# Finer hand-off of the last group's sum-of-squares, scale and block output between ScalarE, GpSimd and VectorE, plus narrower GpSimd multiplies in the shared expert

A Trainium2 kernel in raw Bass, reviewed for correctness before it was run.

## The reference

~~~python
import numpy as np
import jax
import jax.numpy as jnp
def _softmax(x, axis=-1):
    return jax.nn.softmax(x, axis=axis)
def _gelu(x):
    return jax.nn.gelu(x, approximate=True)
def _silu(x):
    return jax.nn.silu(x)
def _sigmoid(x):
    return jax.nn.sigmoid(x)
def _layernorm(x, axis=-1, eps=1e-05):
    m = jnp.mean(x, axis=axis, keepdims=True)
    v = jnp.var(x, axis=axis, keepdims=True)
    return (x - m) / jnp.sqrt(v + eps)
def _scatter_add(tgt, idx, src, axis=0):
    return tgt.at[idx].add(src)
def _segment_sum(src, seg, n):
    return jax.ops.segment_sum(src, seg, n)
kernel_name = 'mk_seq_preln_d1_jaxref_r8_8492e7'
def setup_inputs(seed: int=0):
    np.random.seed(seed)
    _w = jnp.asarray
    def _L0_attn_setup():
        import jax, jax.numpy as jnp
        import numpy as np
        from jax import lax
        NUM_LEVELS = 2
        NUM_HEADS = 16
        LN_EPS = 1e-05
        ATTN_EPS = 1e-06
        def dwconv(x, filt):
            C = x.shape[-1]
            return lax.conv_general_dilated(x, filt[:, None, :], window_strides=(1,), padding='SAME', dimension_numbers=('NWC', 'WIO', 'NWC'), feature_group_count=C)
        def linear_attention(x, num_heads):
            B, N, C = x.shape
            d = C // num_heads
            h = x.reshape(B, N, num_heads, d)
            q = jax.nn.elu(h) + 1.0
            k = q
            v = h
            kv = jnp.einsum('bnhd,bnhe->bhde', k, v)
            z = k.sum(axis=1)
            num = jnp.einsum('bnhd,bhde->bnhe', q, kv)
            den = jnp.einsum('bnhd,bhd->bnh', q, z)[..., None] + ATTN_EPS
            return (num / den).reshape(B, N, C)
        def layer_norm(x, gamma, beta):
            mu = jnp.mean(x, axis=-1, keepdims=True)
            var = jnp.mean(jnp.square(x - mu), axis=-1, keepdims=True)
            return (x - mu) * lax.rsqrt(var + LN_EPS) * gamma + beta
        key = jax.random.key(seed)
        ks = jax.random.split(key, 7)
        B, S, C, K = (8, 512, 128, 4)
        x = jax.random.normal(ks[0], (B, S, C), dtype=jnp.float32)
        scale = 1.0 / np.sqrt(K)
        h_filter = jax.random.normal(ks[1], (K, C), dtype=jnp.float32) * scale
        g_filter = jax.random.normal(ks[2], (K, C), dtype=jnp.float32) * scale
        h_synth = jax.random.normal(ks[3], (K, C), dtype=jnp.float32) * scale
        g_synth = jax.random.normal(ks[4], (K, C), dtype=jnp.float32) * scale
        norm_gamma = jnp.ones((C,), dtype=jnp.float32)
        norm_beta = jnp.zeros((C,), dtype=jnp.float32)
        return {'x': x, 'h_filter': h_filter, 'g_filter': g_filter, 'h_synth': h_synth, 'g_synth': g_synth, 'norm_gamma': norm_gamma, 'norm_beta': norm_beta}
    _L0_attn_in = _L0_attn_setup()
    def _L0_ffn_setup():
        import jax, jax.numpy as jnp
        import numpy as np
        import math
        E = 16
        TOP_K = 2
        D = 128
        F = 512
        SH = 256
        key = jax.random.key(seed)
        ks = jax.random.split(key, 10)
        s = lambda k, shape, fan: jax.random.normal(k, shape, jnp.float32) / np.sqrt(fan)
        return {'x': jax.random.normal(ks[0], (32, 32, D), jnp.float32), 'gate_w': s(ks[1], (E, D), D), 'up_w': s(ks[2], (E, F, D), D), 'up_b': s(ks[3], (E, F), D), 'gw': s(ks[4], (E, F, D), D), 'gb': s(ks[5], (E, F), D), 'down_w': s(ks[6], (E, D, F), F), 'down_b': s(ks[7], (E, D), F), 'sh_gate_w': s(ks[8], (SH, D), D), 'sh_up_w': s(ks[9], (SH, D), D), 'sh_down_w': s(jax.random.fold_in(key, 11), (D, SH), SH)}
    _L0_ffn_in = _L0_ffn_setup()
    _d = {'L0_attn_x': _L0_attn_in['x'], 'L0_attn_h_filter': _L0_attn_in['h_filter'], 'L0_attn_g_filter': _L0_attn_in['g_filter'], 'L0_attn_h_synth': _L0_attn_in['h_synth'], 'L0_attn_g_synth': _L0_attn_in['g_synth'], 'L0_attn_norm_gamma': _L0_attn_in['norm_gamma'], 'L0_attn_norm_beta': _L0_attn_in['norm_beta'], 'L0_ffn_gate_w': _L0_ffn_in['gate_w'], 'L0_ffn_up_w': _L0_ffn_in['up_w'], 'L0_ffn_up_b': _L0_ffn_in['up_b'], 'L0_ffn_gw': _L0_ffn_in['gw'], 'L0_ffn_gb': _L0_ffn_in['gb'], 'L0_ffn_down_w': _L0_ffn_in['down_w'], 'L0_ffn_down_b': _L0_ffn_in['down_b'], 'L0_ffn_sh_gate_w': _L0_ffn_in['sh_gate_w'], 'L0_ffn_sh_up_w': _L0_ffn_in['sh_up_w'], 'L0_ffn_sh_down_w': _L0_ffn_in['sh_down_w']}
    _x0 = _d['L0_attn_x']
    _d['L0_attn_x'] = jax.random.normal(jax.random.fold_in(jax.random.key(seed), 1), (2, 1024, 128), dtype=_x0.dtype)
    del _x0
    return _d
def reference(L0_attn_x, L0_attn_h_filter, L0_attn_g_filter, L0_attn_h_synth, L0_attn_g_synth, L0_attn_norm_gamma, L0_attn_norm_beta, L0_ffn_gate_w, L0_ffn_up_w, L0_ffn_up_b, L0_ffn_gw, L0_ffn_gb, L0_ffn_down_w, L0_ffn_down_b, L0_ffn_sh_gate_w, L0_ffn_sh_up_w, L0_ffn_sh_down_w):
    def _L0_attn_ref(x, h_filter, g_filter, h_synth, g_synth, norm_gamma, norm_beta):
        import jax, jax.numpy as jnp
        import numpy as np
        from jax import lax
        NUM_LEVELS = 2
        NUM_HEADS = 16
        LN_EPS = 1e-05
        ATTN_EPS = 1e-06
        def dwconv(x, filt):
            C = x.shape[-1]
            return lax.conv_general_dilated(x, filt[:, None, :], window_strides=(1,), padding='SAME', dimension_numbers=('NWC', 'WIO', 'NWC'), feature_group_count=C)
        def linear_attention(x, num_heads):
            B, N, C = x.shape
            d = C // num_heads
            h = x.reshape(B, N, num_heads, d)
            q = jax.nn.elu(h) + 1.0
            k = q
            v = h
            kv = jnp.einsum('bnhd,bnhe->bhde', k, v)
            z = k.sum(axis=1)
            num = jnp.einsum('bnhd,bhde->bnhe', q, kv)
            den = jnp.einsum('bnhd,bhd->bnh', q, z)[..., None] + ATTN_EPS
            return (num / den).reshape(B, N, C)
        def layer_norm(x, gamma, beta):
            mu = jnp.mean(x, axis=-1, keepdims=True)
            var = jnp.mean(jnp.square(x - mu), axis=-1, keepdims=True)
            return (x - mu) * lax.rsqrt(var + LN_EPS) * gamma + beta
        low = x
        highs = []
        lens = []
        for _ in range(NUM_LEVELS):
            lens.append(low.shape[1])
            l = dwconv(low, h_filter)[:, ::2]
            h = dwconv(low, g_filter)[:, ::2]
            highs.append(h)
            low = l
        low = linear_attention(low, NUM_HEADS)
        for h, L in zip(reversed(highs), reversed(lens)):
            up_l = jnp.repeat(low, 2, axis=1)[:, :L]
            up_h = jnp.repeat(h, 2, axis=1)[:, :L]
            low = dwconv(up_l, h_synth) + dwconv(up_h, g_synth)
        return layer_norm(x + low, norm_gamma, norm_beta)
    def _L0_ffn_ref(x, gate_w, up_w, up_b, gw, gb, down_w, down_b, sh_gate_w, sh_up_w, sh_down_w):
        import jax, jax.numpy as jnp
        import numpy as np
        import math
        E = 16
        TOP_K = 2
        D = 128
        F = 512
        SH = 256
        B, S, Dm = x.shape
        h = x.reshape(-1, Dm)
        T = h.shape[0]
        scores = jax.nn.sigmoid(h @ gate_w.T)
        cap = math.ceil(T / E * TOP_K)
        topk_score, topk_ids = jax.lax.top_k(scores.T, cap)
        xin = h[topk_ids]
        up = jnp.einsum('ecd,efd->ecf', xin, up_w) + up_b[:, None, :]
        g = jnp.einsum('ecd,efd->ecf', xin, gw) + gb[:, None, :]
        eo = jax.nn.silu(g) * up
        eo = jnp.einsum('ecf,edf->ecd', eo, down_w) + down_b[:, None, :]
        flat = (eo * topk_score[..., None]).reshape(-1, Dm)
        out = jnp.zeros_like(h).at[topk_ids.reshape(-1)].add(flat)
        out = out.reshape(B, S, Dm)
        shared = jax.nn.silu(jnp.einsum('bsd,fd->bsf', x, sh_gate_w)) * jnp.einsum('bsd,fd->bsf', x, sh_up_w)
        shared = jnp.einsum('bsf,df->bsd', shared, sh_down_w)
        return out + shared
    x = L0_attn_x
    x = x + _L0_attn_ref(_layernorm(x, axis=-1), L0_attn_h_filter, L0_attn_g_filter, L0_attn_h_synth, L0_attn_g_synth, L0_attn_norm_gamma, L0_attn_norm_beta)
    x = x + _L0_ffn_ref(_layernorm(x, axis=-1), L0_ffn_gate_w, L0_ffn_up_w, L0_ffn_up_b, L0_ffn_gw, L0_ffn_gb, L0_ffn_down_w, L0_ffn_down_b, L0_ffn_sh_gate_w, L0_ffn_sh_up_w, L0_ffn_sh_down_w)
    return x
_drawn_inputs = setup_inputs
def setup_inputs(seed=0):
    import zlib
    import numpy as np
    out = dict(_drawn_inputs(seed))
    spreads = {'L0_attn_norm_gamma': (1.0, 0.2), 'L0_attn_norm_beta': (0.0, 0.1)}
    factors = {}
    for name, (base, spread) in spreads.items():
        noise = np.random.default_rng([zlib.crc32(name.encode()), seed]).standard_normal(out[name].shape)
        drawn = base * np.exp(spread * noise) if base else spread * noise
        out[name] = jnp.asarray(drawn.astype(out[name].dtype))
    for name, factor in factors.items():
        out[name] = (out[name] * factor).astype(out[name].dtype)
    return out
~~~

## The kernel before

This version passed the check below.

Parts that the change does not touch are left out, as marked.

~~~python
from contextlib import ExitStack
import concourse.bass as bass
from concourse import mybir
ALU = mybir.AluOpType
ACT = mybir.ActivationFunctionType
AX = mybir.AxisListType
F32 = mybir.dt.float32
F16 = mybir.dt.float16
BF16 = mybir.dt.bfloat16
I32 = mybir.dt.int32
U32 = mybir.dt.uint32
U16 = mybir.dt.uint16
P = 128
LN_EPS = 1e-5
ATTN_EPS = 1e-6
HEAD = 8
def wavelet_attention_moe(nc, x, packed, weights, shared, down_b, out):
    NB, SEQ, C = x.shape
    TOK = NB * SEQ
    E, _, KINDS, FT, _ = weights.shape
    SHT = shared.shape[1] // KINDS
    CAP = -(-TOK * 2 // E)
    BLK = TOK // 256
    BPB = BLK // NB
    NT = TOK // P
    N1, N2 = SEQ // 2, SEQ // 4
    ROW = C + E
    GBUF = 7
    CH = CAP // P
    BITS = 30
    AHEAD = 13
    BETWEEN = (2, 2, 2, 2, 2, 2, 2, 1, 1, 1, 1, 1, 0, 0, 0, 0)
    LOW = 16
    HI = 16
    ROUND16 = 1.5 * 2 ** 27
    h_rows = nc.dram_tensor("h_rows", [TOK, ROW], F32)
    ctx = ExitStack()
    with ctx:
        ctx.enter_context(nc.allow_low_precision(reason="exact integers"))
        def sb(name, shape, dt=F32):
            return ctx.enter_context(nc.sbuf_tensor(name, shape, dt))
        def sem(name):
            return ctx.enter_context(nc.semaphore(name))
        bank = [ctx.enter_context(nc.psum_tensor(f"bank{i}", [P, 512], F32)) for i in range(8)]
# ... lines 45 to 52 left out
        digit = sb("digit", [P, HI, 8], F16)
        half_pow = sb("half_pow", [P, NT])
        consts = sb("consts", [P, packed.shape[1]])
        taps = consts[:, 0:16]
        gate_wT = consts[:, 16:32]
        biasT = consts[:, 32:160].rearrange("p (k j e) -> p k j e", k=2, j=FT)
        gamma_bc = consts[:, 160:160 + C]
        beta_bc = consts[:, 160 + C:160 + 2 * C]
        kvz = sb("kvz", [P, NB, C + C // HEAD])
# ... lines 62 to 69 left out
        logits = sb("logits", [P, 256])
        x_tok = sb("x_tok", [P, NT, C])
        x1 = sb("x1", [P, NT, C])
        hrow = sb("hrow", [P, NT, ROW])
        hT = sb("hT", [P, NT, P])
        wT = sb("wT", [P, E, KINDS, FT, P])
        area = sb("area", [P, 2048 + 4 * 514 + 2 * 516 + 2 * 514 * 2 + 4 * 258])
        at = [0]
        def carve(n, base=None):
# ... lines 79 to 82 left out
            return a
        xn_tok = carve(2048, 0).rearrange("p (i c) -> p i c", i=NT)
        xp = carve(4 * 514).rearrange("p (r b n) -> p r b n", r=2, b=NB)
        l1p = carve(2 * 516).rearrange("p (b n) -> p b n", b=NB)
# ... lines 87 to 113 left out
        vT = flat_hrow[:, 512:512 + 4 * 132].rearrange("p (k c) -> p k c", k=4)
        down_b_bc = x_tok
        junk = sb("junk", [P, 3, 256], BF16)
        sgate = sb("sgate", [P, 2, 512])
        SGB = 1024 // CAP
        sgate_e = sgate[:, :, :].rearrange("p t n -> p (t n)").rearrange("p (s n) -> p s n", n=CAP)
        UP_BANKS = [bank[i] for i in (0, 1, 2, 6, 7)]
        def up_bank(q):
            return UP_BANKS[q % len(UP_BANKS)]
        slots = [bank[i][:, 0:256].rearrange("p (r e k) -> p r k e", r=2, k=BLK) for i in (5, 6)]
        def by_token(v):
            return v[:, :].rearrange("p (r k e) -> p r k e", r=2, k=BLK)
        stats = sb("stats", [P, NT, 6])
        mean_var = sb("mean_var", [P, NT, 2])
        var_eps = sb("var_eps", [P, NT])
        rstd = sb("rstd", [P, NT])
        sum_var = sb("sum_var", [P, NT])
        shift = sb("shift", [P, NT])
        cnt = sb("cnt", [P, 8], BF16)
        neg_half8 = sb("neg_half8", [P, P], BF16)
        below = sb("below", [P, 256], BF16)
        search = sb("search", [P, 16])
        sh_hid = sb("sh_hid", [P, 2, 2, 512])
        sh_up = sb("sh_up", [P, 2, 512])
        sh_down = sb("sh_down", [P, 512])
        diag_c = sh_hid[:, :, :, :].rearrange("p s t n -> p (s t n)")[:, 0:10 * P].rearrange("p (k c) -> p k c", k=10)
        squares = sh_down[:, :].rearrange("p (t c) -> p t c", t=4)
        itab = sb("itab", [P, 32])
# ... lines 142 to 152 left out
        s_rstd = sem("s_rstd")
        s_sq = sem("s_sq")
        s_sumrstd = sem("s_sumrstd")
        s_const = sem("s_const")
        s_shift = sem("s_shift")
# ... lines 158 to 173 left out
        s_stats = sem("s_stats")
        s_x1b = sem("s_x1b")
        s_hnv = sem("s_hnv")
        s_centre = sem("s_centre")
# ... lines 178 to 218 left out
        s_posT = sem("s_posT")
        s_slots = sem("s_slots")
        s_beta = sem("s_beta")
        s_hot = sem("s_hot")
        s_tab = sem("s_tab")
        s_itab = sem("s_itab")
        s_itT = sem("s_itT")
        s_itTe = sem("s_itTe")
        s_spread = sem("s_spread")
        s_rows = sem("s_rows")
        s_gath = [sem(f"s_gath{i}") for i in range(GBUF)]
        s_xsT = sem("s_xsT")
        s_xs = sem("s_xs")
        s_gu = sem("s_gu")
        s_sil = sem("s_sil")
        s_hid = sem("s_hid")
        s_dn = sem("s_dn")
        s_eb = sem("s_eb")
        s_eo = sem("s_eo")
        s_scat = sem("s_scat")
        s_dve = sem("s_dve")
        s_act = sem("s_act")
        x_v = x.rearrange("b (k p r) c -> p (b k) (r c)", p=P, r=2)
        out_v = out.rearrange("b (k p r) c -> p (b k) (r c)", p=P, r=2)
        out_rows = out.rearrange("b s c -> (b s) c")
        h_v = h_rows[:, :].rearrange("(k p r) c -> p k (r c)", p=P, r=2)
        PHASE = ((1, 0), (0, 1), (1, 1), (0, 2))
        TAPS = (((0, 0), (1, 1), (2, 2)), ((3, 1), (4, 2)))
        def tap_sum(f, k):
            return (taps[:, 8 + 4 * f:9 + 4 * f], comb[:, f, 2:3], taps[:, 11 + 4 * f:12 + 4 * f],
                    comb[:, f, 0:1], comb[:, f, 1:2])[k]
        NORMS = [("x", 0), ("x", 1), ("x1", 0), ("x1", 1), ("x1", 2), ("x1", 3)]
        def norm_no(kind, g):
            return NORMS.index((kind, g)) + 1
        def norm_tiles_of(n):
            kind, g = NORMS[n - 1]
            return tiles(g) if kind == "x" else group(g)
        LAST = NT // 4 - 1
        def group(g):
            return slice(4 * g, 4 * g + 4)
        def psum_t(i):
            return bank[i // 4][:, (i % 4) * P:(i % 4 + 1) * P]
        def tiles(b):
            return slice(b * NT // NB, (b + 1) * NT // NB)
        ROUNDS = [b for b in range(BITS - LOW - 2, -1, -2)] + [b for b in range(LOW - 2, -1, -2)]
        PERIOD = 5
        ODD_BANK = (bank[5], bank[4])
        ROUNDS_HIGH = (BITS - LOW) // 2
        def keys_of(r):
            return halves[:, 1, :] if r < ROUNDS_HIGH else both[:, :]
        block = ctx.enter_context(nc.Block())
        @block.sync
        def _(sp):
            def load_x(h):
                sp.dma_start(x_tok[:, 4 * h:4 * h + 4, :].rearrange("p (k r) c -> p k (r c)", r=2),
                             x_v[:, 2 * h:2 * h + 2, :]).then_inc(s_x[h], 16)
            load_x(0)
            load_x(1)
            sp.dma_start(consts[:, :], packed).then_inc(s_const, 16)
            load_x(2)
            load_x(3)
            sp.wait_ge(s_x[3], 16)
            sp.dma_start(sh_wT[:, :, :], shared).then_inc(s_shw, 16)
            for e in range(E):
                sp.dma_start(wT[:, e, :, :, :], weights[e]).then_inc(s_wT[e], 16)
            for b in range(NB):
                sp.wait_ge(s_hna, 2 + b)
                if b:
                    sp.wait_ge(s_hnv, 1)
                sp.wait_ge(s_hrow, 1)
                sp.dma_start(h_v[:, b * BPB:(b + 1) * BPB, :],
                             hrow[:, tiles(b), :].rearrange("p (k r) c -> p k (r c)", r=2)).then_inc(s_hstore, 16)
            sp.dma_start(down_b_bc[:, :, :].rearrange("p e c -> p (e c)"),
                         down_b.rearrange("e c -> (e c)").partition_broadcast(P)).then_inc(s_db_in, 16)
            for n in range(NT // 4):
                if n < LAST - 1:
                    sp.wait_ge(s_base, n + 1)
                else:
                    sp.wait_ge(s_lastbase, n - LAST + 2)
                sp.dma_start(out_v[:, 2 * n:2 * n + 2, :],
                             x1[:, 4 * n:4 * n + 4, :].rearrange("p (k r) c -> p k (r c)", r=2)).then_inc(s_store, 16)
            sp.wait_ge(s_hstore, 16 * NB)
            sp.wait_ge(s_store, 16 * (NT // 4))
            sp.wait_ge(s_scat, 16 * CH * E)
        @block.gpsimd
        def _(pool):
# ... lines 305 to 307 left out
                ins.then_inc(s_pool, 1)
                pool.wait_ge(s_pool, step[0])
            link(pool.memset(ident[:, :], 0.0))
            pool.affine_select(out=ident[:, :], in_=ident[:, :], compare_op=ALU.not_equal, fill=1.0, base=0,
                               pattern=[[-1, P]], channel_multiplier=1).then_inc(s_ident, 1)
            pool.memset(half_pow[:, :], -0.5)
            pool.memset(xp[:, :, :, 0:1], 0.0)
            pool.memset(xp[:, :, :, N1 + 1:N1 + 2], 0.0)
            pool.memset(l1p[:, :, 0:1], 0.0)
            pool.memset(l1p[:, :, N1 + 1:N1 + 4], 0.0)
            pool.memset(vT[:, :, C:C + 1], 1.0)
            for band, n in ((h1p, N1), (r1p, N1), (h2p, N2), (ap_, N2)):
                pool.memset(band[:, :, 0:1], 0.0)
                last = pool.memset(band[:, :, n + 1:n + 2], 0.0)
            last.then_inc(s_pad, 1)
            link(pool.memset(same8[:, :], 1.0))
            link(pool.affine_select(out=same8[:, :], in_=same8[:, :], compare_op=ALU.is_ge, fill=0.0, base=0,
                                    pattern=[[-8, 16], [0, 8]], channel_multiplier=1))
            link(pool.affine_select(out=same8[:, :], in_=same8[:, :], compare_op=ALU.is_ge, fill=0.0, base=7,
                                    pattern=[[8, 16], [0, 8]], channel_multiplier=-1))
            pool.tensor_copy(ident_h[:, :], ident[:, :])
            pool.tensor_copy(same8_bf[:, :], same8[:, :])
            pool.tensor_scalar(neg_half8[:, :], same8[:, :], -0.5, 0.0, ALU.mult, ALU.add)
            pool.memset(cnt[:, 4:6], 0.0)
            pool.memset(cnt[:, 6:7], float(P))
            pool.affine_select(out=earlier[:, :], in_=same8[:, :], compare_op=ALU.is_ge, fill=0.0, base=-1,
                               pattern=[[1, P]], channel_multiplier=-1)
            link(pool.memset(sel_lo[:, :], 1.0))
            link(pool.affine_select(out=sel_lo[:, :], in_=sel_lo[:, :], compare_op=ALU.is_ge, fill=0.0, base=0,
                                    pattern=[[1, P]], channel_multiplier=-8))
            link(pool.affine_select(out=sel_lo[:, :], in_=sel_lo[:, :], compare_op=ALU.is_ge, fill=0.0, base=7,
                                    pattern=[[-1, P]], channel_multiplier=8))
            pool.iota(digit[:, :, :], pattern=[[-1, HI], [0, 8]], base=-1, channel_multiplier=0,
                      allow_small_or_imprecise_dtypes=True)
            pool.iota(token_no[:, :], pattern=[[1, 2], [256, BLK], [0, E]], base=0, channel_multiplier=2,
                      allow_small_or_imprecise_dtypes=True).then_inc(s_masks, 1)
            def norm_scale(n):
                w = norm_tiles_of(n)
                pool.wait_ge(s_stats, n)
                pool.tensor_tensor(rstd[:, w], var_eps[:, w], half_pow[:, w], ALU.pow).then_inc(s_rstd, 1)
            def sum_scale(g):
                pool.wait_ge(s_sq, g + 1)
                link(pool.tensor_scalar(sum_var[:, group(g)], sum_var[:, group(g)], 1.0, LN_EPS, ALU.mult, ALU.add))
                pool.tensor_tensor(sum_var[:, group(g)], sum_var[:, group(g)], half_pow[:, group(g)],
                                   ALU.pow).then_inc(s_sumrstd, 1)
            norm_scale(norm_no("x", 0))
            norm_scale(norm_no("x", 1))
            pool.wait_ge(s_xna, NB)
            pool.wait_ge(s_r1v, 1)
            for i in range(8, 12):
                last = pool.tensor_tensor(x_tok[:, i, :], x_tok[:, i, :], beta_bc, ALU.add)
            last.then_inc(s_beta, 1)
            sum_scale(0)
            sum_scale(1)
            norm_scale(norm_no("x1", 0))
            sum_scale(2)
            norm_scale(norm_no("x1", 1))
            sum_scale(3)
            norm_scale(norm_no("x1", 2))
            norm_scale(norm_no("x1", 3))
            def shared_add(n):
                pool.wait_ge(s_shdn, n + 1)
                for k in range(4):
                    x1_k = x1[:, 4 * n + k, :]
                    last = pool.tensor_tensor(x1_k, sh_down[:, k * P:(k + 1) * P], x1_k, ALU.add)
                last.then_inc(s_base, 1)
            for n in range(LAST):
                for t in range(SHT):
                    pool.wait_ge(s_shsil, SHT * n + t + 1)
                    pool.wait_ge(s_shupe, SHT * n + t + 1)
                    if n >= 2:
                        pool.wait_ge(s_shout, n - 1)
                    for k in range(0, 512, P):
                        last = pool.tensor_tensor(sh_hid[:, n % 2, t, k:k + P], sh_up[:, t, k:k + P], sgate[:, t, k:k + P],
                                                  ALU.mult)
                    last.then_inc(s_shhid, 1)
                if n:
                    shared_add(n - 1)
            pool.wait_ge(s_itTe, 1)
            pool.memset(cnt[:, 7:8], 0.0)
            def gather(e, c):
                g, k = divmod(e, 8)
                if e % 8 == 0 and c == 0:
                    pool.wait_ge(s_rows, g + 1)
                if e >= GBUF and c == 0:
                    pool.wait_ge(s_eo, CH * (e - GBUF + 1))
                pool.indirect_dma_start(out=gath[:, e % GBUF, c, :], out_offset=None, in_=h_rows[:, :],
                                        in_offset=bass.IndirectOffsetOnAxis(ap=rows[:, g, c, k:k + 1], axis=0),
                                        ).then_inc(s_gath[e % GBUF], 16)
            def scatter(e):
                g, k = divmod(e, 8)
                if e == 0:
                    pool.wait_ge(s_store, 16 * (NT // 4))
                else:
                    pool.wait_ge(s_scat, 16 * CH * e)
                for c in range(CH):
                    pool.wait_ge(s_eo, CH * e + c + 1)
                    pool.indirect_dma_start(out=out_rows, in_=eo[:, e % 2, c, :], in_offset=None,
                                            out_offset=bass.IndirectOffsetOnAxis(ap=rows[:, g, c, k:k + 1], axis=0),
                                            compute_op=ALU.add).then_inc(s_scat, 16)
            pool.wait_ge(s_hstore, 16 * NB)
            for chunk in range(AHEAD):
                gather(*divmod(chunk, CH))
            chunk = AHEAD
            for e in range(E):
                scatter(e)
                for _ in range(BETWEEN[e]):
                    gather(*divmod(chunk, CH))
                    chunk += 1
        def weigh(act, e):
            act.wait_ge(s_eb, e + 1)
            for c in range(CH):
                act.activation(eo[:, e % 2, c, :], eo[:, e % 2, c, :], ACT.Copy,
                               scale=gath[:, e % GBUF, c, C + e:C + e + 1]).then_inc(s_eo, 1)
        @block.scalar
        def _(act):
# ... lines 424 to 432 left out
            def norm_x(b):
                act.wait_ge(s_shift, b + 1)
                norm_tiles(range(8 * b + 1, 8 * b + 8, 2), lambda i: xn_tok[:, i, :],
                           lambda i: x_tok[:, i, :]).then_inc(s_xna, 1)
            def keep_xp(b, r):
                act.wait_ge(s_xnT, 2 * b + r + 1)
                act.copy(xp[:, r, b, 1:N1 + 1], bank[2 * b + r][:, :]).then_inc(s_xp, 1)
            act.wait_ge(s_ident, 1)
            act.wait_ge(s_const, 16)
            diagonals(diag[:, 0:4, :], ident[:, :], [taps[:, 4 + k:5 + k] for k in range(4)])
            act.wait_ge(s_gcp, 1)
            act.copy(gate_cT[:, :], bank[6][:, 0:E]).then_inc(s_gc, 1)
            norm_x(0)
            act.wait_ge(s_pad, 1)
            keep_xp(0, 0)
            keep_xp(0, 1)
            norm_x(1)
            keep_xp(1, 0)
            keep_xp(1, 1)
            act.wait_ge(s_comb, 1)
            act.wait_ge(s_centre, 1)
            diagonals(diag_c[:, 5:10, :], centre[:, :], [tap_sum(1, k) for k in range(5)])
            act.wait_ge(s_h1, 1)
            act.copy(h1p[:, 0, 1:N1 + 1], bank[4][:, :]).then_inc(s_h1a, 1)
            diagonals(diag[:, 6:8, :], ident[:, :], [tap_sum(1, k) for k in (3, 4)])
            diagonals(diag[:, 4:6, :], ident[:, :], [tap_sum(0, k) for k in (3, 4)])
            act.wait_ge(s_l2, 1)
            act.activation(expf[:, :], l2f[:, :], ACT.Exp).then_inc(s_exp, 1)
            act.wait_ge(s_qvT, 1)
            act.copy(vT[:, :, 0:C], bank[6][:, :].rearrange("p (k c) -> p k c", k=4)).then_inc(s_vT, 1)
            act.wait_ge(s_qvT, 2)
            act.copy(kT[:, :], bank[7][:, :]).then_inc(s_kT, 1)
            diagonals(diag_c[:, 0:5, :], centre[:, :], [tap_sum(0, k) for k in range(5)])
            act.wait_ge(s_attnT, 2)
            act.copy(ap_[:, 1, 1:N2 + 1], bank[7][:, 0:N2]).then_inc(s_apa, 1)
            def keep_odd(b):
                act.wait_ge(s_up2, b + 1)
                act.copy(r1p[:, b, 2:N1 + 2:2], ODD_BANK[b][:, 0:N2]).then_inc(s_r1a, 1)
            keep_odd(0)
            def square_sum(g):
                act.wait_ge(s_up1, g + 1)
                if g:
                    act.wait_ge(s_sq, g)
                for i in range(4 * g, 4 * g + 4):
                    last = act.activation(squares[:, i % 4, :], psum_t(i), ACT.Square, scale=C ** -0.5, accum_out=sum_var[:, i:i + 1])
                last.then_inc(s_sq, 1)
            def features(those):
                act.wait_ge(s_shift, norm_no("x1", those[0] // 4))
                return norm_tiles(those, lambda i: hrow[:, i, 0:C], lambda i: x1[:, i, :])
            def keep_x1T(g):
                act.wait_ge(s_x1Tp, g + 1)
                act.copy(x1T[:, g % 2, :], bank[6 + g % 2][:, :]).then_inc(s_x1T, 1)
            def keep_hT(g):
                act.wait_ge(s_hTp, g + 1)
                act.copy(hT[:, group(g), :].rearrange("p i t -> p (i t)"), bank[6 + g % 2][:, :]).then_inc(s_hT, 1)
            keep_odd(1)
            square_sum(0)
            square_sum(1)
            square_sum(2)
            keep_x1T(0)
            features(range(4)).then_inc(s_hna, 1)
            square_sum(3)
            keep_x1T(1)
            features(range(4, 8)).then_inc(s_hna, 1)
            keep_x1T(2)
            keep_x1T(3)
            act.wait_ge(s_scT, 1)
            act.activation(score2[:, :].rearrange("p (t r) -> p r t", r=2), bank[5][:, 0:256].rearrange("p (r t) -> p r t", r=2),
                           ACT.Sigmoid).then_inc(s_score, 1)
            act.activation(hrow[:, :, C:ROW].rearrange("p (k r) e -> p k r e", r=2),
                           logits[:, :].rearrange("p (r e k) -> p k r e", r=2, e=E), ACT.Sigmoid).then_inc(s_hrow, 1)
            keep_hT(0)
            def keep_down(n):
                act.wait_ge(s_shout, n + 1)
                if n:
                    act.wait_ge(s_base, n)
                act.copy(sh_down[:, :], bank[4][:, :]).then_inc(s_shdn, 1)
            def count_third(r):
                act.wait_ge(s_cand, r + 1)
                if r == 0:
                    act.wait_ge(s_score, 1)
                act.activation(below[:, :], keys_of(r), ACT.Sign, bias=search[:, 4:5], scale=-1.0,
                               accum_out=cnt[:, 2:3]).then_inc(s_cnta, 1)
            def keep_shared(n, part):
                t, kind = divmod(part, 2)
                if kind:
                    act.wait_ge(s_shu, SHT * n + t + 1)
                    act.copy(sh_up[:, t, :], bank[2 + t][:, :]).then_inc(s_shupe, 1)
                    return
                if n:
                    act.wait_ge(s_shhid, SHT * (n - 1) + t + 1)
                act.wait_ge(s_shg, SHT * n + t + 1)
                act.activation(sgate[:, t, :], bank[t][:, :], ACT.Silu).then_inc(s_shsil, 1)
            def keep_part(r):
                n, part = divmod(r, PERIOD)
# ... lines 528 to 531 left out
            for r in range(len(ROUNDS)):
# ... lines 533 to 537 left out
                if r == PERIOD:
                    features((4 * LAST, 4 * LAST + 1))
                if r == PERIOD + 1:
                    features((4 * LAST + 2,))
                if r == PERIOD + 2:
                    features((4 * LAST + 3,)).then_inc(s_hna, 1)
                if r in (8, 12):
                    keep_hT(r // 4)
# ... lines 546 to 548 left out
            for part in (0, 2):
                keep_shared(LAST, part)
            for q in range(E * FT):
                e, j = divmod(q, FT)
# ... lines 553 to 561 left out
        def _(dve):
# ... lines 563 to 567 left out
            def row_stats(n, src):
# ... lines 569 to 576 left out
                link(last)
                dve.tensor_scalar(var_eps[:, w], mean_var[:, w, 1], LN_EPS, None, ALU.add).then_inc(s_stats, 1)
            def norm_shift(n):
                w = norm_tiles_of(n)
# ... lines 581 to 588 left out
            dve.tensor_scalar(centre[:, :], ident[:, :], -1.0 / C, None, ALU.add).then_inc(s_centre, 1)
            tok = lambda i: x_tok[:, i, :]
            row_stats(1, tok)
            dve.wait_ge(s_const, 16)
# ... lines 593 to 601 left out
            for b in range(NB):
                dve.wait_ge(s_xp, 2 * b + 2)
                dst = l1p[:, b, 1:N1 + 1]
                for k, (r, o) in enumerate(PHASE):
                    src = xp[:, r, b, o:o + N1]
                    if k == 0:
                        ins = dve.tensor_scalar(dst, src, taps[:, 0:1], None, ALU.mult)
                    else:
                        ins = dve.scalar_tensor_tensor(dst, src, taps[:, k:k + 1], dst, ALU.mult, ALU.add)
                    if k < 3:
# ... lines 612 to 646 left out
            for b in range(NB):
                dve.tensor_scalar(kvz[:, b, C:], same8[:, 0:P:HEAD], kv[:, b, C:C + 1], None, ALU.mult)
            dve.tensor_tensor(kvz[:, :, 0:C], kv[:, :, 0:C],
                              same8[:, :].unsqueeze(1).to_broadcast([P, NB, P]), ALU.mult).then_inc(s_kvm, 1)
            link(level1_even(1, r1_even))
            link(level1_even(2, r1_even))
            dve.wait_ge(s_nd, 1)
            nd = [bank[6 + b][:, 0:2 * (C + 16)].rearrange("p (t c) -> p t c", t=2) for b in range(NB)]
            dve.tensor_scalar(rden[:, 0, :, :], nd[0][:, :, C:], ATTN_EPS, None, ALU.add)
            link(dve.tensor_scalar(rden[:, 1, :, :], nd[1][:, :, C:], ATTN_EPS, None, ALU.add))
            link(dve.reciprocal(rden[:, :, :, :], rden[:, :, :, :]))
            for b in range(NB):
                dve.tensor_tensor(attn_tok[:, b, :, :].rearrange("p t (h d) -> p t h d", d=HEAD),
                                  nd[b][:, :, 0:C].rearrange("p t (h d) -> p t h d", d=HEAD),
                                  rden[:, b, :, :].unsqueeze(3).to_broadcast([P, N2 // P, C // HEAD, HEAD]),
                                  ALU.mult).then_inc(s_attn, 1)
            dve.wait_ge(s_attnT, 1)
            dve.tensor_copy(ap_[:, 0, 1:N2 + 1], bank[6][:, 0:N2]).then_inc(s_apv, 1)
            def finish_even(b):
                dve.wait_ge((s_apv, s_apa)[b], 1)
                dst = r1p[:, b, 1:N1 + 1:2]
                for k, o in TAPS[0]:
                    ins = dve.scalar_tensor_tensor(dst, ap_[:, b, o:o + N2], tap_sum(0, k), dst, ALU.mult, ALU.add)
                    if k < 2:
                        link(ins)
                ins.then_inc(s_r1v, 1)
            finish_even(0)
            for k in range(3):
                link(high1(k))
            high1(3).then_inc(s_h1v, 1)
            finish_even(1)
            def add_beta(g):
                dve.tensor_tensor(x_tok[:, group(g), :], x_tok[:, group(g), :],
                                  beta_bc.unsqueeze(1).to_broadcast([P, 4, C]), ALU.add)
            dve.wait_ge(s_xna, NB)
            add_beta(0)
            add_beta(1)
            def x1_t(i):
                return x1[:, i, :]
            def block_out(g):
                dve.wait_ge(s_sumrstd, g + 1)
                for i in range(4 * g, 4 * g + 4):
                    last = dve.scalar_tensor_tensor(x1[:, i, :], psum_t(i), sum_var[:, i:i + 1], gamma_bc, ALU.mult, ALU.mult)
                link(last)
                dve.tensor_tensor(x1[:, group(g), :], x1[:, group(g), :], x_tok[:, group(g), :], ALU.add).then_inc(s_x1b, 1)
            def stats_of_x1(g):
                dve.wait_ge(s_x1b, g + 1)
                row_stats(norm_no("x1", g), x1_t)
            def features(g):
                dve.wait_ge(s_shift, norm_no("x1", g))
                norm_tiles(range(4 * g, 4 * g + 4), lambda i: hrow[:, i, 0:C], x1_t).then_inc(s_hnv, 1)
            for g in range(LAST + 1):
                if g >= 2:
                    norm_shift(norm_no("x1", g - 2))
                if g == 2:
                    dve.wait_ge(s_beta, 1)
                if g == LAST:
                    add_beta(LAST)
                block_out(g)
                stats_of_x1(g)
            norm_shift(norm_no("x1", LAST - 1))
            features(2)
            dve.wait_ge(s_rstd, norm_no("x1", LAST))
            dve.wait_ge(s_logit, 1)
            dve.tensor_tensor(logits[:, :].rearrange("p (r e k) -> p r e k", r=2, e=E),
                              bank[4][:, 0:256].rearrange("p (r e k) -> p r e k", r=2, e=E),
                              rstd[:, :].rearrange("p (k r) -> p r k", r=2).unsqueeze(2).to_broadcast([P, 2, E, BLK]),
                              ALU.mult).then_inc(s_scaled, 1)
            norm_shift(norm_no("x1", LAST))
            low, high = halves[:, 0, :], halves[:, 1, :]
            thr, reached, cand, base, ktab, found = (search[:, a:b] for a, b in ((0, 1), (1, 2), (2, 5), (5, 8), (8, 11),
                                                                                 (14, 15)))
            dve.memset(thr, -0.5)
            for k in range(3):
                dve.memset(ktab[:, k:k + 1], float(k + 1))
                last = dve.memset(cand[:, k:k + 1], float((k + 1) << ROUNDS[0]) - 0.5)
            last.then_inc(s_cand, 1)
            dve.wait_ge(s_score, 1)
            dve.wait_ge(s_cand, 1)
            def raise_thr(step_up):
                return dve.scalar_tensor_tensor(thr, reached, step_up, thr, ALU.mult, ALU.add)
            keys = high
            owed = None
            for r, bit in enumerate(ROUNDS):
                unit = 1.0 if r < ROUNDS_HIGH else 2.0 ** -LOW
                for k in range(2):
                    last = dve.tensor_scalar(junk[:, k, :], keys, cand[:, k:k + 1], 0.0, ALU.is_ge, ALU.add,
# ... lines 734 to 745 left out
                if bit:
# ... lines 747 to 749 left out
                    owed = unit * (1 << bit)
                else:
                    owed = None
                    link(raise_thr(unit * (1 << bit)))
# ... lines 754 to 778 left out
            def one_hot(dst, k, g):
                part = slot_h[:, k, :].rearrange("p (n e) -> p n e", e=8)[:, g::2, :]
                return dve.tensor_tensor(dst[:, g::2, :, :], part.unsqueeze(2).to_broadcast([P, NT, HI, 8]),
                                         digit[:, :, :].unsqueeze(1).to_broadcast([P, NT, HI, 8]), ALU.is_equal)
            def times_token(g):
                lo = one_lo[:, g::2, :, :]
                tok_g = token_no[:, :].rearrange("p (n e) -> p n e", e=8)[:, g::2, :]
                return dve.tensor_tensor(lo, lo, tok_g.unsqueeze(2).to_broadcast([P, NT, HI, 8]), ALU.mult)
            def own_expert(g):
                dve.wait_ge(s_tab, g + 1)
# ... lines 789 to 803 left out
            def add_shared(n, src):
                x1_n = x1[:, group(n), :].rearrange("p i c -> p (i c)")
                dve.wait_ge(s_shout, n + 1)
                dve.tensor_tensor(x1_n, src[:, :], x1_n, ALU.add).then_inc(s_lastbase, 1)
# ... lines 808 to 815 left out
            for t in range(SHT):
                dve.wait_ge(s_shsil, SHT * LAST + t + 1)
                dve.wait_ge(s_shu, SHT * LAST + t + 1)
                dve.tensor_tensor(sh_hid[:, LAST % 2, t, :], bank[2 + t][:, :], sgate[:, t, :], ALU.mult).then_inc(s_lasthid, 1)
            add_shared(LAST - 1, bank[4])
            times_token(1)
            one_hot(one_hi, 0, 1).then_inc(s_hot, 1)
            add_shared(LAST, bank[6])
            def keep_x(e):
                dve.wait_ge(s_xsT, e + 1)
                if e >= 2:
                    dve.wait_ge(s_gu, FT * (e - 1))
                dve.tensor_copy(xselT[:, e % 2, :], bank[5 if e else 3][:, 0:CAP]).then_inc(s_xs, 1)
            own_expert(1)
            keep_table(1)
# ... lines 831 to 852 left out
        def _(pe):
# ... lines 854 to 958 left out
            def turn_x1(n):
                pe.wait_ge(s_x1b, n + 1)
                if n >= 2:
                    pe.wait_ge(s_x1T, n - 1)
                for t in range(4):
                    last = pe.transpose(bank[6 + n % 2][:, t * P:(t + 1) * P], x1[:, 4 * n + t, :], ident[:, :])
                last.then_inc(s_x1Tp, 1)
            synth2_high(2)
# ... lines 967 to 970 left out
            def features_T(n):
                pe.wait_ge(s_hna, 1)
                if n == 0:
                    pe.wait_ge(s_x1T, LAST + 1)
                if n == 2:
                    pe.wait_ge(s_hnv, 1)
                else:
                    pe.wait_ge(s_hna, min(n + 1, 3))
                if n >= 2:
# ... lines 980 to 991 left out
            WARM_T = (0, 0, 7, 0)
            WARM_1 = 10
            WARM_I, WARM_E, WARM_S, WARM_L, WARM_C = 5, 3, 6, 3, 10
            pe.wait_ge(s_gc, 1)
            for g in range(1, LAST + 1):
                turn_x1(g)
                router(g - 1)
                stay_warm(WARM_T[g], bank[5])
            last = router(LAST)
            last.then_inc(s_logit, 1)
            stay_warm(WARM_L, bank[7])
# ... lines 1003 to 1023 left out
            def shared_down(n, t):
                if n < LAST:
                    pe.wait_ge(s_shhid, SHT * (n + 1))
                else:
                    pe.wait_ge(s_lasthid, SHT)
                if 0 < n < LAST:
                    pe.wait_ge(s_shdn, n)
                for k in range(SHT):
                    last = pe.matmul(bank[6 if n == LAST else 4][:, t * P:(t + 1) * P], sh_hid[:, n % 2, k, t * P:(t + 1) * P], sh_wT[:, 4 + k, :],
                                     start=(k == 0), stop=(k == SHT - 1))
                if t == 3:
# ... lines 1035 to 1038 left out
            for r in range(len(ROUNDS)):
                count(r + 1)
                n, part = divmod(r, PERIOD)
                if n < LAST and part < 4:
                    shared_up(n, part // 2, part % 2)
                    if n:
# ... lines 1045 to 1053 left out
            for t in range(4):
                shared_down(LAST - 1, t)
            pe.wait_ge(s_pos, 1)
            for i in (5, 6):
# ... lines 1058 to 1062 left out
            for t in range(4):
                shared_up(LAST, t // 2, t % 2)
            stay_warm(WARM_I, bank[7])
            def table(g):
                pe.wait_ge(s_hot, g + 1)
                for i in range(NT):
                    n = 2 * i + g
                    last = pe.matmul(bank[6 + g][:, 0:P], one_hi[:, n, :, :].rearrange("p a e -> p (a e)"),
                                     one_lo[:, n, :, :].rearrange("p b e -> p (b e)"), start=(i == 0), stop=(i == NT - 1))
                last.then_inc(s_tab, 1)
            def turn_table(g):
# ... lines 1074 to 1081 left out
            spread(0)
            pe.wait_ge(s_shsil, SHT * (LAST + 1))
            stay_warm(WARM_1, bank[1])
            for t in range(4):
                shared_down(LAST, t)
            stay_warm(WARM_E, bank[1])
            table(1)
            pe.wait_ge(s_rows, 1)
            turn_table(1)
            def turn_x(e):
# ... lines 1092 to 1096 left out
                for c in range(CH):
                    last = pe.transpose(bank[5 if e else 3][:, c * P:(c + 1) * P], gath[:, e % GBUF, c, 0:C], ident[:, :])
                last.then_inc(s_xsT, 1)
            turn_x(0)
            spread(1)
            LAG = 2
# ... lines 1103 to 1131 left out
_OUTS = [((2, 1024, 128), 'float32')]
def _laid_out(inputs):
# ... lines 1134 to 1137 left out
    E, F, D = ffn("up_w").shape
# ... lines 1139 to 1151 left out
def kernel(**inputs):
# ... lines 1153 to 1158 left out
    for name, a in _laid_out(inputs).items():
        arrays[f"in_{name}_dram"] = a
        args.append(nc.dram_tensor(f"in_{name}_dram", a.shape, _mybir.dt.from_np(a.dtype), kind="ExternalInput").ap())
    for i, (shape, dtype) in enumerate(_OUTS):
        dt = _mybir.dt.from_np(_np.dtype(dtype))
        args.append(nc.dram_tensor(f"out_{i}_dram", shape, dt, kind="ExternalOutput").ap())
# ... lines 1165 to 1168 left out
~~~

## The change

The last group of four token tiles is on the critical path of the second layer norm, so its work is cut into two pairs of tiles. ScalarE signals after tiles 12 and 13, GpSimd turns those two sums into scales, and VectorE starts on that pair while ScalarE finishes tiles 14 and 15. The `SUMS` table gives each piece its column range, and `s_x1b` still counts whole groups. The shared expert's GpSimd multiplies go from 128 to 64 columns each, so that each holds the SBUF port shared with VectorE for less time.

~~~diff
--- before.py
+++ after.py
@@ -255,8 +255,9 @@
             return tiles(g) if kind == "x" else group(g)
         LAST = NT // 4 - 1
         def group(g):
             return slice(4 * g, 4 * g + 4)
+        SUMS = [group(0), group(1), group(2), slice(NT - 4, NT - 2), slice(NT - 2, NT)]
         def psum_t(i):
             return bank[i // 4][:, (i % 4) * P:(i % 4 + 1) * P]
         def tiles(b):
             return slice(b * NT // NB, (b + 1) * NT // NB)
@@ -344,13 +345,13 @@
             def norm_scale(n):
                 w = norm_tiles_of(n)
                 pool.wait_ge(s_stats, n)
                 pool.tensor_tensor(rstd[:, w], var_eps[:, w], half_pow[:, w], ALU.pow).then_inc(s_rstd, 1)
-            def sum_scale(g):
-                pool.wait_ge(s_sq, g + 1)
-                link(pool.tensor_scalar(sum_var[:, group(g)], sum_var[:, group(g)], 1.0, LN_EPS, ALU.mult, ALU.add))
-                pool.tensor_tensor(sum_var[:, group(g)], sum_var[:, group(g)], half_pow[:, group(g)],
-                                   ALU.pow).then_inc(s_sumrstd, 1)
+            def sum_scale(n):
+                w = SUMS[n]
+                pool.wait_ge(s_sq, n + 1)
+                link(pool.tensor_scalar(sum_var[:, w], sum_var[:, w], 1.0, LN_EPS, ALU.mult, ALU.add))
+                pool.tensor_tensor(sum_var[:, w], sum_var[:, w], half_pow[:, w], ALU.pow).then_inc(s_sumrstd, 1)
             norm_scale(norm_no("x", 0))
             norm_scale(norm_no("x", 1))
             pool.wait_ge(s_xna, NB)
             pool.wait_ge(s_r1v, 1)
@@ -362,8 +363,9 @@
             norm_scale(norm_no("x1", 0))
             sum_scale(2)
             norm_scale(norm_no("x1", 1))
             sum_scale(3)
+            sum_scale(4)
             norm_scale(norm_no("x1", 2))
             norm_scale(norm_no("x1", 3))
             def shared_add(n):
                 pool.wait_ge(s_shdn, n + 1)
@@ -376,11 +378,11 @@
                     pool.wait_ge(s_shsil, SHT * n + t + 1)
                     pool.wait_ge(s_shupe, SHT * n + t + 1)
                     if n >= 2:
                         pool.wait_ge(s_shout, n - 1)
-                    for k in range(0, 512, P):
-                        last = pool.tensor_tensor(sh_hid[:, n % 2, t, k:k + P], sh_up[:, t, k:k + P], sgate[:, t, k:k + P],
-                                                  ALU.mult)
+                    for k in range(0, 512, 64):
+                        last = pool.tensor_tensor(sh_hid[:, n % 2, t, k:k + 64], sh_up[:, t, k:k + 64],
+                                                  sgate[:, t, k:k + 64], ALU.mult)
                     last.then_inc(s_shhid, 1)
                 if n:
                     shared_add(n - 1)
             pool.wait_ge(s_itTe, 1)
@@ -473,8 +475,10 @@
                 act.wait_ge(s_up1, g + 1)
                 if g:
                     act.wait_ge(s_sq, g)
                 for i in range(4 * g, 4 * g + 4):
+                    if i == NT - 2:
+                        last.then_inc(s_sq, 1)
                     last = act.activation(squares[:, i % 4, :], psum_t(i), ACT.Square, scale=C ** -0.5, accum_out=sum_var[:, i:i + 1])
                 last.then_inc(s_sq, 1)
             def features(those):
                 act.wait_ge(s_shift, norm_no("x1", those[0] // 4))
@@ -683,13 +687,17 @@
             add_beta(1)
             def x1_t(i):
                 return x1[:, i, :]
             def block_out(g):
-                dve.wait_ge(s_sumrstd, g + 1)
-                for i in range(4 * g, 4 * g + 4):
-                    last = dve.scalar_tensor_tensor(x1[:, i, :], psum_t(i), sum_var[:, i:i + 1], gamma_bc, ALU.mult, ALU.mult)
-                link(last)
-                dve.tensor_tensor(x1[:, group(g), :], x1[:, group(g), :], x_tok[:, group(g), :], ALU.add).then_inc(s_x1b, 1)
+                for n in (g,) if g < LAST else (3, 4):
+                    w = SUMS[n]
+                    dve.wait_ge(s_sumrstd, n + 1)
+                    for i in range(w.start, w.stop):
+                        last = dve.scalar_tensor_tensor(x1[:, i, :], psum_t(i), sum_var[:, i:i + 1], gamma_bc,
+                                                        ALU.mult, ALU.mult)
+                    link(last)
+                    last = dve.tensor_tensor(x1[:, w, :], x1[:, w, :], x_tok[:, w, :], ALU.add)
+                last.then_inc(s_x1b, 1)
             def stats_of_x1(g):
                 dve.wait_ge(s_x1b, g + 1)
                 row_stats(norm_no("x1", g), x1_t)
             def features(g):
~~~

## The check

The check is the build for the chip, then a run in the instruction-level simulator with its race detector on. The run must end, and the outputs must be finite and agree with the reference within bounds. The ways it can end:

A. it passes
B. a data race: two accesses to the same memory (SBUF, PSUM or DRAM) that nothing orders, a PSUM bank conflict among them
C. a semaphore race: a wait that different increments can meet, or an increment or clear that is not ordered with a wait and can change what the wait sees
D. deadlock or hang: instructions wait on each other for ever, whether the build finds the cycle, the simulator stops, or the run times out
E. NaN or inf turns up in an output or on the way
F. wrong values: finite, but they differ from the reference by more than the check allows
G. a read of memory that was never written or still holds another tile's data, or an access out of bounds
H. the build refuses the kernel: no space, an operand or instruction that the hardware rules do not allow, or a check of the builder such as low-precision accumulation
I. the chip stops the program with an error

## The review, before the run

With `NT = 16` and `LAST = 3`, `SUMS` is 0:4, 4:8, 8:12, 12:14, 14:16.

**Counts.** `square_sum` raises `s_sq` to 1, 2, 3 for groups 0 to 2. In group 3, `if i == NT - 2: last.then_inc(s_sq, 1)` attaches to tile 13 and gives 4; tile 15 gives 5. GpSimd's `sum_scale(0..4)` waits for 1 to 5 and raises `s_sumrstd` to 5. `block_out` waits for 1, 2, 3, then 4 and 5. `s_x1b` is raised once per group, on the second `tensor_tensor` for the last group, so `turn_x1` and `stats_of_x1` keep their thresholds. Each semaphore here has one incrementing engine.

**Deadlock.** GpSimd reaches `sum_scale(3)` after `norm_scale(norm_no("x1", 1))`, which needs `stats_of_x1(1)`; VectorE has done that before `block_out(3)`. ScalarE's `square_sum(3)` follows `features(range(4))`, whose shift VectorE issues before `block_out(2)`. `sum_scale(4)` depends only on ScalarE. No cycle.

**SBUF.** GpSimd rewrites `sum_var[:, 12:14]` while ScalarE writes columns 14 and 15: the bytes are disjoint. Earlier groups already overlapped this way. VectorE then reads columns 12 and 13 while GpSimd rewrites 14:16, again disjoint. In each half, `link(last)` orders the `x1` products before the add. `add_beta(LAST)` is issued before both halves. `squares` uses slots 0 to 3 once per group behind `act.wait_ge(s_sq, g)`. Reuse of `sh_down` is still behind all squares through `s_sq` 5.

**64-column multiplies.** `range(0, 512, 64)` covers all 512 columns in eight pieces, and the increment stays on the last. Same values, same reuse guards.

**PSUM, the place to distrust.** `psum_t(i)` is `bank[i // 4]`, so tiles 12 to 15 are four column slices of the one bank 3, on all 128 partitions. Before the change, VectorE waited for `s_sumrstd` 4, which followed `s_sq` 4, which followed ScalarE's read of tile 15. Every ScalarE read of bank 3 was therefore ordered before every VectorE read.

Now `s_sq` 4 comes after tile 13. ScalarE goes on with `act.activation(squares[:, i % 4, :], psum_t(i), ACT.Square, ...)` for tiles 14 and 15. Meanwhile `sum_scale(3)` runs and VectorE starts `scalar_tensor_tensor(x1[:, i, :], psum_t(i), ...)` on tiles 12 and 13. Nothing orders these two streams. The wait for `s_sumrstd` 5 comes only at the second half, after the first pair has been read.

By the Trainium skill's PSUM page, two engines in one bank and one 32-partition quadrant at the same time collide, even at disjoint columns and even when both only read. Both operands cover all four quadrants of bank 3.

The overlap is also likely in time. By the Trainium skill's Vector engine cycle table, a 128-column PSUM-source ScalarE operation costs about (172 + 128)/1.2 = 250 ns, so tiles 14 and 15 keep bank 3 busy for about 500 ns. GpSimd needs two tiny operations and a few semaphore hops in that span. Starting early is the point of the split.

Two other visible ScalarE and VectorE pairs avoid this: shared gate and up sit in `bank[t]` and `bank[2 + t]`, and scores and logits in `bank[5]` and `bank[4]`. Those passing parts do not show that unordered reads of one bank are tolerated. If the detector only counts pairs with a write, this version passes, since the bytes are disjoint and neither side writes PSUM.

**Later reuse of banks 0 to 3.** `turn_x1(3)` waits for `s_x1b` 4, which lies behind `s_sumrstd` 5 and `s_sq` 5, so later TensorE writes stay ordered after all these reads.

**Numerics and build.** The formula, dtypes and operand kinds are unchanged; only slice widths differ.

Chances: A 0.35, B 0.58, C 0.02, D 0.02, E 0.005, F 0.01, G 0.005, H 0.005, I 0.005.

Forecast: B.

## The result

The version failed with a data race.

~~~text
PsumBankConflict: PSUM bank conflict (core 0): DVE READ(bank3) and the earlier Activation READ(bank3) both use PSUM bank 3, partitions 0-31, and nothing orders them: the earlier instruction is Activation instruction #59 and engine DVE is only synchronized with Activation instructions through #57. Two engines may not access one 2048-byte PSUM bank within the same 32-partition quadrant at the same time, reads included and whether or not their bytes overlap (here partitions 0-127 on Activation and 0-127 on DVE): the bank is one single-ported RAM per partition and the hardware does not arbitrate. On trn2 the NEFF runs to completion and NRT reports TRAINIUM_NC_ERROR_TYPE_PSUM_COLLISION (NRT_EXEC_COMPLETED_WITH_ERR, code 1004), a colliding read can return corrupted data and a colliding Activation or DVE write is mostly dropped; measured for every pairing of a PE write, an Activation read or write and a DVE read or write in one block, clean across quadrants and across banks. Order the two with a semaphore wait, or put them on different banks. (neuron-cc's scheduler fences such pairs, in a pass concourse does not run; Tile serializes the accesses to each PSUM bank.)
Prior Instruction I-587 : ACT Activation out=[dt.float32@sh_down_set+384:[[512, 128], [1, 128]], dt.float32@sum_var_set+15:[[16, 128], [1, 1]]] in=[dt.float32@bank3_set+384:[[512, 128], [1, 128]], 0, 0.08838834764831845, 0] func=ActivationFunctionType.Square  update:S[s_sq]++1
Current Instruction I-1134 : DVE TensorScalarPtr wait:S[s_sumrstd]>=4 out=[dt.float32@x1_set+1536:[[2048, 128], [1, 128]]] in=[dt.float32@bank3_set:[[512, 128], [1, 128]], dt.float32@sum_var_set+12:[[16, 128], [1, 1]], dt.float32@consts_set+160:[[416, 128], [1, 128]]] op0=AluOpType.mult reverse0=False op1=AluOpType.mult reverse1=False apply_transpose=False is_tensor_scalar_addr=False is_scalar_tensor_tensor=True is_tensor_tensor_scan=False negate_second_output=False 
~~~

## The repair

A later version passed the same check. Against the failing version:

~~~diff
--- before.py
+++ after.py
@@ -685,18 +685,20 @@
             dve.wait_ge(s_xna, NB)
             add_beta(0)
             add_beta(1)
             def x1_t(i):
                 return x1[:, i, :]
             def block_out(g):
                 for n in (g,) if g < LAST else (3, 4):
                     w = SUMS[n]
                     dve.wait_ge(s_sumrstd, n + 1)
+                    if g == LAST:
+                        dve.wait_ge(s_sq, LAST + 2)
                     for i in range(w.start, w.stop):
                         last = dve.scalar_tensor_tensor(x1[:, i, :], psum_t(i), sum_var[:, i:i + 1], gamma_bc,
                                                         ALU.mult, ALU.mult)
                     link(last)
                     last = dve.tensor_tensor(x1[:, w, :], x1[:, w, :], x_tok[:, w, :], ALU.add)
                 last.then_inc(s_x1b, 1)
             def stats_of_x1(g):
                 dve.wait_ge(s_x1b, g + 1)
                 row_stats(norm_no("x1", g), x1_t)
~~~

## Why

**The fault.** `psum_t(i)` returns `bank[i // 4]`, so tiles 12 to 15 are four 128-column slices of bank 3, each on all 128 partitions. ScalarE reads all four in `square_sum(3)`, and VectorE reads all four in `block_out(3)`. The reads left unordered by the change are of disjoint columns, but the bank is shared.

Before the change, the only `s_sq` increment of that group came after tile 15. GpSimd's `sum_scale(3)` waited for it, and VectorE waited for the resulting `s_sumrstd` 4. That chain carried two facts. The scales were ready, and ScalarE had finished this group's reads of bank 3.

The change adds `if i == NT - 2:` with `last.then_inc(s_sq, 1)`. With `NT = 16` this is reached on the trip `i = 14`, where `last` is still tile 13's activation. So `s_sq` 4 now means that tile 13 is done, and 5 means tile 15. The chain to VectorE's first half becomes:

- ScalarE finishes tile 13, and `s_sq` is 4.
- GpSimd scales `sum_var` columns 12 and 13, and `s_sumrstd` is 4.
- VectorE passes `dve.wait_ge(s_sumrstd, n + 1)` with `n = 3` and reads bank 3 for tile 12.

ScalarE's reads of tiles 14 and 15 lie outside that chain. The wait for `s_sumrstd` 5 comes only in the second half, after the first pair's bank reads.

**The message.** It matches this count.

- The prior instruction reads `bank3_set+384` and accumulates into `sum_var_set+15`. Since 384 = 3 × 128, this is tile 15, and it carries the increment of `s_sq`.
- The current one waits for `s_sumrstd` >= 4, reads `bank3_set` at offset 0 with `sum_var_set+12`, and writes `x1_set+1536` = 12 × 128. This is tile 12.
- The tool calls the prior instruction Activation #59 and says VectorE is synchronized only through #57. Each trip of the loop issues one activation, so if #59 is tile 15 then #58 is tile 14 and #57 is tile 13, the one that raises `s_sq` to 4.

**The repair.** `if g == LAST:` with `dve.wait_ge(s_sq, LAST + 2)` makes VectorE wait for `s_sq` 5, which tile 15's activation raises. On the trip `n = 3` this stands before the first read of bank 3 in `block_out(3)`, so all four ScalarE reads of `square_sum(3)` come first. That is a real ordering and cures the conflict. The check is not merely silenced.

On the trip `n = 4` the same wait adds no order. `s_sumrstd` 5 already follows `s_sq` 5 through `sum_scale(4)`, and VectorE has passed the wait once. Leaving it out of that trip is not run.

The original wait on `s_sumrstd` is still needed, because it orders GpSimd's rewrite of `sum_var` before VectorE's use of it.

The repaired version keeps `SUMS`, the early increment, five calls of `sum_scale` and the 64-column multiplies, and it passes. The check finds no fault in those parts once the bank is fenced. The multiplies touch only SBUF and have nothing to do with the fault.

The repair gives up the overlap of VectorE's PSUM reads with ScalarE's last two squares. By the code, GpSimd can still scale columns 12 and 13 during those squares, and VectorE can work on the first pair while GpSimd scales the second.

**Not settled.** The message states that nothing orders the two reads. It does not show that they coincided in simulated time. It names tile 15, and tile 14 was equally unordered by the count above. No timing is shown, so the effect of the split or of the repair on speed is unknown.

## On a chip

Yes, if the two reads overlap in time. By the Trainium skill's page "PSUM — Partial Sum Buffer", a ScalarE read against a VectorE read in one bank and 32-partition quadrant raises `PSUM_COLLISION` (status 1004), even at disjoint columns, and colliding readers mostly get wrong data. No chip run of this kernel is shown, so how often the two would meet is unknown.

## The review in hindsight

The review forecast B and named the two streams, ScalarE on tiles 14 and 15 and VectorE on tiles 12 and 13, from which the tool reported one pair. The deciding step was to compare what the wait proved before and after: "Every ScalarE read of bank 3 was therefore ordered before every VectorE read", then "Now `s_sq` 4 comes after tile 13". It mapped tiles 12 to 15 to bank 3 through `psum_t` instead of stopping at disjoint columns, which had sufficed for `sum_var`.

Two smaller points. The estimate that ScalarE holds the bank for about 500 ns rests on a general cycle formula, and the claim that GpSimd fits inside it was given no figure. The reported conflict rests on missing order, so the estimate was not needed. The ground the review printed for A, at 0.35, was "If the detector only counts pairs with a write". The chip rule it had cited covers reads against reads, and the detector turned out to follow that rule.

## What to carry to other kernels

When a completion signal is moved earlier or split, list everything the old wait implied, including that the producing engine had finished with the PSUM bank. Then check which of those facts the new signal still proves. For PSUM, check order per bank and 32-partition quadrant: disjoint columns do not help, and two reads by different engines conflict too. To overlap two engines on pieces of one result, consider different banks or quadrants for the pieces, or a fence on the bank with the SBUF work still overlapped, as in the repair here, and check the data dependences again either way.
